# A change to a kernel

A Trainium2 kernel in raw Bass. Each change is traced through the code before it is run; then its result is given, and at the end why.

## The inputs

From the reference program:

~~~python
kernel_name = 'mk_adj_ffn_d2_adj_r2_c61b6f'
~~~

The reference program's inputs, by name, type and shape:

~~~text
x: float32 [128, 64, 128]
adj: float32 [128, 64, 64]
L0_gnn_epsilon: float32 []
L0_gnn_W1: float32 [128, 512]
L0_gnn_b1: float32 [512]
L0_gnn_rms_weight: float32 [512]
L0_gnn_W2: float32 [512, 128]
L0_gnn_b2: float32 [128]
L0_ffn_W1: float32 [128, 512]
L0_ffn_b1: float32 [512]
L0_ffn_Wg: float32 [512, 8]
L0_ffn_bg: float32 [8]
L0_ffn_Wd: float32 [8, 512, 128]
L0_ffn_bd: float32 [8, 128]
L1_gnn_W: float32 [128, 128]
L1_gnn_b: float32 [128]
L1_ffn_Wr: float32 [128, 8]
L1_ffn_br: float32 [8]
L1_ffn_W1: float32 [8, 128, 256]
L1_ffn_b1: float32 [8, 256]
L1_ffn_W2: float32 [8, 256, 128]
L1_ffn_b2: float32 [8, 128]
L1_ffn_gamma: float32 [128]
L1_ffn_beta: float32 [128]
~~~

## The kernel

This version passes the check below. Parts that the changes do not touch are left out, as marked.

~~~python
from contextlib import ExitStack
import concourse.bass as bass
from concourse import mybir
F32 = mybir.dt.float32
F16 = mybir.dt.float16
I32 = mybir.dt.int32
U32 = mybir.dt.uint32
ALU = mybir.AluOpType
ACT = mybir.ActivationFunctionType
AX = mybir.AxisListType
P = 128
GRAPHS, NODES, D = 128, 64, 128
HID = 512
EXPERTS = 8
FF = 256
TOKENS = GRAPHS * NODES
TILES = TOKENS // P
PER = 4
GROUPS = TILES // PER
WIDE = PER * P
CH = HID // P
# ... lines 22 to 28 stand in the diff
RMS_EPS = 1e-6
CAPACITY = float(-(-TOKENS * 5 // (4 * EXPERTS)))
BATCHES = (TILES + EXPERTS + PER - 1) // PER
# ... lines 32 to 34 left out
REGION = EXPERTS * STRIDE + (BLOCKS - TILES) * P
class Group:
    LIMIT = GROUPS
    def __init__(self, i, off):
        self.i, self.off = i, off
        self.parity = off % 2
        self.half = i + off // 2
        self.n = i * 2 + off
    def plus(self, k):
        return type(self)(self.i, self.off + k)
    def live(self):
        return not isinstance(self.n, int) or 0 <= self.n < self.LIMIT
    def tile(self, t):
        return self.n * PER + t
# ... lines 49 to 52 left out
def reached(eng, sem, count):
    if not isinstance(count, int) or count > 0:
        eng.wait_ge(sem, count)
def over_groups(eng, body, lead, tail, kind=Group, ahead=1):
    pairs = (kind.LIMIT - lead - ahead) // 2
    for n in range(lead):
        body(kind(0, n))
    with eng.Fori(0, pairs) as i:
        body(kind(i, lead))
        body(kind(i, lead + 1))
    for n in range(lead + 2 * pairs, kind.LIMIT + tail):
        body(kind(0, n))
def build(nc, x_in, adj_in, eps_in, gw1_in, gb1_in, rms_in, gw2_in, gb2_in, fw1_in, fb1_in, wg_in,
# ... lines 66 to 72 left out
    class Carve:
        def __init__(self, tensor):
            self.tensor, self.at = tensor, 0
        def take(self, *shape, dt=F32):
            n = 1
            for s in shape:
                n *= s
            words = n if dt == F32 else n // 2
            v = self.tensor[:, self.at:self.at + words]
            self.at += words
            if dt == F16:
                v = v.bitcast(F16)
            if len(shape) == 2:
                v = v.rearrange("p (a b) -> p a b", b=shape[1])
            if len(shape) == 3:
                v = v.rearrange("p (a b c) -> p a b c", b=shape[1], c=shape[2])
            return v
    with ctx:
        X = sb("X", [P, TILES, D])
        XN3 = sb("XN3", [P, TILES, D])
        ROWS_IN = nc.dram_tensor("rows_in", (REGION, D), F32)
# ... lines 94 to 98 left out
        FW1 = [sb(f"FW1{s}", [P, HID], F16) for s in "HL"]
        NWT = [sb(f"NWT{s}", [P, D], F16) for s in "HL"]
        PIECE = 512
        L1_PIECE = EXPERTS
        PIECES = L1_PIECE + EXPERTS
        WEXP = sb("WEXP", [P, PIECES, 2 * PIECE + D], F16)
        W1_AT, W2_AT = (0, PIECE), (FF, PIECE + FF)
# ... lines 106 to 112 stand in the diff
            n_rows += n
        BROW = sb("BROW", [2, n_rows], F16)
        ROWS_A = row_at["nb"]
        ROWSCALE = sb("ROWSCALE", [2, 1])
        def brow(k, a, n):
            return BROW[0:2, row_at[k] + a:row_at[k] + a + n]
        IDENT = sb("IDENT", [P, P])
# ... lines 120 to 122 left out
        ONES16 = sb("ONES16", [P, P], F16)
        BEFORE16 = sb("BEFORE16", [P, P], F16)
# ... lines 125 to 128 left out
        POS = sb("POS", [P, TILES], U32)
# ... lines 130 to 132 left out
        RIOTA = sb("RIOTA", [P, EXPERTS])
# ... lines 134 to 137 left out
        FB1 = sb("FB1", [P, CH])
        FB1R = sb("FB1R", [CH, P])
        BGB = sb("BGB", [P, EXPERTS])
# ... lines 141 to 152 left out
        WORK = sb("WORK", [P, WORK_WORDS])
        PS = ctx.enter_context(nc.psum_tensor("PS", [P, 8, 512], F32))
# ... lines 155 to 157 left out
        S_GW2 = near.take(CH, D)
        late = Carve(SLOT3[:])
        S_FW1 = late.take(HID)
# ... lines 161 to 171 stand in the diff
        A_GH = [a2.take(WIDE, dt=F16) for _ in range(2)]
        A_GL = [a2.take(WIDE, dt=F16) for _ in range(2)]
        A_SS = [a2.take(1) for _ in range(2)]
# ... lines 175 to 179 left out
        A_RSTD = [a2.take(PER) for _ in range(2)]
        hidden_at = a2.at
        A_H = [a2.take(HID) for _ in range(4)]
# ... lines 183 to 217 stand in the diff
        PROB_SUM = b.take(TILES, 1)
        s_x = Carve(XN3[:, :, :].rearrange("p a b -> p (a b)"))
# ... lines 220 to 223 left out
        S_HL = [s_x.take(CH, WIDE, dt=F16) for _ in range(2)]
        assert s_x.at <= TILES * D
# ... lines 226 to 232 stand in the diff
        C_Y = [c.take(PER, D) for _ in range(2)]
        C_XN = c.take(PER, D)
# ... lines 235 to 252 left out
        D_NB = d.take(PER)
# ... lines 254 to 265 left out
        w_near, w_late = sem("weights_near"), sem("weights_late")
# ... lines 267 to 269 left out
        prep_hi, prep_done, transposed = sem("weights_hi_ready"), sem("weights_ready"), sem("weights_transposed")
        piece_scaled, piece_lo = sem("piece_scaled"), sem("piece_lo_ready")
        load = [sem("load_even"), sem("load_odd")]
        store = [sem("store_even"), sem("store_odd")]
        A = {k: sem("A_" + k) for k in (
            "mv", "veps", "rstd", "xn", "xn_hi", "xn_lo",
            "offd", "deg", "dis",
            "adjT", "adj_hi", "adj_lo",
            "agg", "agg_hi", "agg_lo",
            "h", "sq", "seps", "rs", "norm",
            "silu", "hT", "hT_hi", "hT_lo",
            "y", "x1")}
        B = {k: sem("B_" + k) for k in (
            "mv", "veps", "rstd", "nb", "xn", "xT", "xT_hi", "xT_lo",
            "h", "gelu", "logits", "lg", "step", "onehot", "rank", "pos")}
        zeroed, scattered, cleared = sem("B_zeroed"), sem("B_scattered"), sem("B_cleared")
        T = {k: sem("T_" + k) for k in ("ends", "tails", "step", "numbers", "rows", "table", "places", "z", "exp", "prob")}
        S = {k: sem("S_" + k) for k in (
            "xT", "xT_hi", "xT_lo", "h", "gelu", "h_hi", "h_lo", "y", "out")}
# ... lines 289 to 319 left out
        def _(sp):
# ... lines 321 to 335 left out
            def late_weights():
                sp.wait_ge(buffers_clear, 3)
                for dst, src in ((S_FW1, fw1_in), (S_WG, wg_in.rearrange("(c p) e -> p c e", p=P)), (S_NW, nw_in),
                                 (FB1R[:], fb1_in.rearrange("(c p) -> c p", p=P)), (BGB[:], bg_in.partition_broadcast(P)),
                                 (BR[:], br_in.partition_broadcast(P)), (GAMMA[:], gamma_in.partition_broadcast(P)),
                                 (BETA[:], beta_in.partition_broadcast(P)), (WR[:], wr_in),
# ... lines 342 to 350 stand in the diff
            def l1_expert_weights():
                sp.dma_start(S_EXP[:, L1_PIECE:, 0:FF], ew1_in.rearrange("e d f -> d e f")).then_inc(w_experts_l1, 16)
# ... lines 353 to 356 left out
            sp.wait_ge(zeroed, 1)
# ... lines 358 to 374 left out
            def s_load(q):
                rows = block_numbers(q, 1, REGION // P - 1)
# ... lines 377 to 414 left out
        def _(pool):
# ... lines 416 to 447 left out
            def ln_power(g, k, sems):
                power(NORM[k]["rs"], NORM[k]["ve"], sems["veps"], g.n + 1, sems["rstd"], PER)
            def a_rstd(g):
                power(A_RSTD[g.parity], A_VE[g.parity], A["veps"], g.n + 1, A["rstd"], PER)
            def a_offd(g):
                pool.wait_ge(load[g.parity], g.half * 48 + 48)
                reached(pool, A["deg"], g.n)
                nc.gpsimd.tensor_tensor(A_OFF, A_ADJ[g.parity], NOTI[:, :].unsqueeze(1).broadcast_to([P, PER, P]), ALU.mult).then_inc(A["offd"], 1)
            def a_xlo(g):
                j = g.parity
                pool.wait_ge(A["xn_hi"], g.n + 1)
                pool.wait_ge(A["xn"], g.n + 1)
                reached(pool, A["agg"], g.n - 1)
                nc.gpsimd.tensor_tensor(A_XL[j], A_XN[j], A_XH[j], ALU.subtract).then_inc(A["xn_lo"], 1)
# ... lines 462 to 467 stand in the diff
                        n = g.tile(t)
                        power(A_RS[t % 2], A_SE[t % 2], A["seps"], n + 1, A["rs"], 1)
# ... lines 470 to 483 stand in the diff
                                        ALU.subtract).then_inc(piece_lo, 1)
            a_offd(Group(0, 0))
            a_rstd(Group(0, 0))
# ... lines 487 to 505 stand in the diff
                    n = g.tile(t)
                    nc.gpsimd.indirect_dma_start(out=C_Y[g.parity][:, t], out_offset=None, in_=ROWS_OUT[:, :],
                                                 in_offset=bass.IndirectOffsetOnAxis(ap=POS[:, n:n + 1], axis=0)).then_inc(gathered[g.parity], 16)
# ... lines 509 to 542 left out
        def _(act):
# ... lines 544 to 558 left out
            def late_rows_hi():
                nc.scalar.activation(M_ROWB, S_ROWB, ACT.Copy, scale=ROWSCALE[:, 0:1]).then_inc(prep_hi, 1)
                nc.scalar.activation(EBIAS[:], S_EB, ACT.Copy, scale=SCALE).then_inc(prep_hi, 1)
# ... lines 562 to 567 left out
            def adj_hi(g):
                act.wait_ge(A["adjT"], g.n + 1)
                nc.scalar.activation(ADJH[:, bass.ds(g.n * PER, PER), :], PS[:, 0, :].rearrange("p (a b) -> p a b", b=P), ACT.Copy).then_inc(A["adj_hi"], 1)
            def xn_hi(g):
                act.wait_ge(A["xn"], g.n + 1)
                reached(act, A["agg"], g.n - 1)
                nc.scalar.activation(A_XH[g.parity], A_XN[g.parity], ACT.Copy).then_inc(A["xn_hi"], 1)
# ... lines 575 to 581 stand in the diff
                        n = g.tile(t)
                        act.wait_ge(A["h"], n + 1)
                        reached(act, A["rs"], n - 1)
                        reached(act, A["sq"], n - 1)
                        nc.scalar.activation(A_JUNK[t % 2], PS[:, 2 + t % 2, :], ACT.Square, scale=UNSCALE * HID ** -0.5,
                                             accum_out=A_SS[t % 2]).then_inc(A["sq"], 1)
                    if t == 0 and g.plus(1).live():
                        adj_hi(g.plus(1))
                    g1, t1 = behind(g, t, 1)
                    g2, t2 = behind(g, t, 2)
                    if g2.live():
                        n = g2.tile(t2)
                        act.wait_ge(A["hT"], n + 1)
                        reached(act, A["y"], n - 1)
                        nc.scalar.activation(A_HH[t2 % 2], PS[:, 4 + t2 % 2, :].rearrange("p (a b) -> p a b", b=P), ACT.Copy).then_inc(A["hT_hi"], 1)
                    if t == 0 and g.plus(1).live():
                        xn_hi(g.plus(1))
                    if t == 1 and g.plus(-1).live():
                        piece(g.plus(-1))
                    if g1.live():
                        n = g1.tile(t1)
                        act.wait_ge(A["norm"], n + 1)
# ... lines 604 to 652 stand in the diff
                act.wait_ge(S["xT"], q.n + 1)
                reached(act, S["h"], (q.n - 1) * CH)
                nc.scalar.activation(S_XH[q.parity], PS[:, 0, :], ACT.Copy).then_inc(S["xT_hi"], 1)
            def s_gelu(q, c):
                act.wait_ge(S["h"], q.n * CH + c + 1)
                reached(act, S["h_lo"], q.n * CH - CH + c + 1)
                nc.scalar.activation(S_H[:, c], PS[:, 1 + c, :], ACT.Gelu, bias=FB1[:, c:c + 1], scale=UNSCALE).then_inc(S["gelu"], 1)
# ... lines 660 to 710 left out
            def d_norm(g):
# ... lines 712 to 715 left out
                for t in range(PER):
                    last = nc.scalar.activation(D_NORM[g.parity][:, t], PS[:, 4 + g.parity, t * D:(t + 1) * D], ACT.Identity,
                                                bias=D_NB[:, t:t + 1], scale=NORM["D"]["rs"][:, t:t + 1])
# ... lines 719 to 732 left out
        def _(dve):
            def split_rows(dst, staged, masked):
                return nc.vector.scalar_tensor_tensor(dst, staged, SCALE, masked, ALU.mult, ALU.subtract)
            def near_lo():
# ... lines 737 to 742 left out
                nc.vector.tensor_tensor(EPSL[:], EPSI, EPSH[:], ALU.subtract).then_inc(prep_done, 1)
                dve.wait_ge(prep_hi, 1)
                split_rows(BROW[:, 0:ROWS_A], S_ROWA, M_ROWA)
                for n, (dst, src) in enumerate(((GW1, S_GW1), (GW2, S_GW2))):
                    dve.wait_ge(prep_hi, n + 2)
                    nc.vector.scalar_tensor_tensor(dst[1][:], src, SCALE, dst[0][:], ALU.mult, ALU.subtract).then_inc(prep_done, 1)
            def late_lo():
# ... lines 750 to 766 stand in the diff
                dve.drain()
                for t in range(PER):
                    last = nc.vector.bn_aggr(mv[:, t], st[:, t])
                last.then_inc(s_mv, 1)
                dve.wait_ge(s_mv, at)
                nc.vector.tensor_scalar(ve, mv[:, :, 1], LN_EPS, None, ALU.add).then_inc(s_ve, 1)
# ... lines 773 to 778 left out
            def ln_stats(g, k, sems):
                statistics(x_tile(g), NORM[k]["st"], NORM[k]["mv"], NORM[k]["ve"], sems["mv"], sems["veps"], g.n + 1)
            def ln_shift(k, at, sems):
                dve.wait_ge(sems["rstd"], at)
                nc.vector.scalar_tensor_tensor(NORM[k]["nb"], NORM[k]["mv"][:, :, 0], -1.0, NORM[k]["rs"], ALU.mult, ALU.mult).then_inc(sems["nb"], 1)
            def a_stats(g):
                dve.wait_ge(load[g.parity], g.half * 48 + 48)
                statistics(x_tile(g), A_STATS[g.parity], A_MV[g.parity], A_VE[g.parity], A["mv"], A["veps"], g.n + 1)
# ... lines 787 to 791 left out
                normalise(lambda t: A_XN[j][:, t], x_tile(g), A_MV[j], A_RSTD[j], A["xn"])
            def a_deg(g):
                dve.wait_ge(A["offd"], g.n + 1)
                nc.vector.tensor_reduce(DEG[:, bass.ds(g.n * PER, PER)], A_OFF, AX.X, ALU.add).then_inc(A["deg"], 1)
            def a_adjlo(g):
                dve.wait_ge(A["adj_hi"], g.n + 1)
                s = bass.ds(g.n * PER, PER)
                nc.vector.tensor_tensor(ADJL[:, s, :], PS[:, 0, :].rearrange("p (a b) -> p a b", b=P), ADJH[:, s, :], ALU.subtract).then_inc(A["adj_lo"], 1)
# ... lines 800 to 806 stand in the diff
                    g1, t1 = behind(g, t, 1)
# ... lines 808 to 813 stand in the diff
                        reached(dve, A["hT"], n - 3)
                        nc.vector.scalar_tensor_tensor(A_H[t1], PS[:, 2 + t1 % 2, :], A_RS[t1 % 2][:, 0:1], RMSW[:],
                                                       ALU.mult, ALU.mult).then_inc(A["norm"], 1)
                    if t == 2 and g.plus(2).live():
                        a_stats(g.plus(2))
                    if g.live():
                        dve.wait_ge(A["sq"], g.tile(t) + 1)
                        nc.vector.tensor_scalar(A_SE[t % 2], A_SS[t % 2], RMS_EPS, None, ALU.add).then_inc(A["seps"], 1)
                    if t == 3 and up.live():
                        a_agglo(up)
                    if t == 1 and up.live():
                        a_adjlo(up)
                    if g2.live():
                        n = g2.tile(t2)
                        dve.wait_ge(A["hT_hi"], n + 1)
                        reached(dve, A["y"], n - 1)
# ... lines 830 to 849 stand in the diff
            dve.wait_ge(const_done, 1)
            nc.vector.tensor_scalar(HALVES[:, 0:1], LANE[:], float(NODES), None, ALU.is_lt)
            nc.vector.tensor_scalar(HALVES[:, 1:2], LANE[:], float(NODES), None, ALU.is_ge)
            nc.vector.tensor_scalar(ROWSCALE[:], IDENT[0:2, 1:2], SCALE, None, ALU.mult).then_inc(row_scale, 1)
            a_adjlo(g0)
            a_xn(g0)
            a_deg(g0)
# ... lines 857 to 921 stand in the diff
                ins.then_inc(T["step"], 1)
                dve.wait_ge(T["step"], step[0])
# ... lines 924 to 964 left out
                nc.vector.tensor_tensor(S_XL[q.parity], PS[:, 0, :], S_XH[q.parity], ALU.subtract).then_inc(S["xT_lo"], 1)
# ... lines 966 to 1001 left out
                nc.vector.tensor_tensor(C_XL, PS[:, 0, :], C_XH, ALU.subtract).then_inc(C["xT_lo"], 1)
# ... lines 1003 to 1023 left out
                nc.vector.tensor_tensor(ADJL[:, s, :], PS[:, 1, :].rearrange("p (a b) -> p a b", b=P), ADJH[:, s, :], ALU.subtract).then_inc(E["xT_lo"], 1)
# ... lines 1025 to 1117 left out
                nc.vector.scalar_tensor_tensor(D_NB, NORM["D"]["mv"][:, :, 0], -1.0, NORM["D"]["rs"], ALU.mult, ALU.mult).then_inc(DD["nb"], 1)
# ... lines 1119 to 1121 left out
            def d_body(g):
                for t in range(PER):
                    g2, t2 = behind(g, t, 2)
                    a2, ta2 = behind(g, t, -2)
# ... lines 1126 to 1141 left out
        def _(pe):
            pe.wait_ge(const_done, 1)
            def product(dst, lhs, rhs, start=True, stop=True):
                nc.tensor.matmul(dst, lhs[0], rhs[0], start=start, stop=False)
                nc.tensor.matmul(dst, lhs[0], rhs[1], start=False, stop=False)
# ... lines 1147 to 1153 stand in the diff
            def a_aggregate(g):
# ... lines 1155 to 1163 stand in the diff
                    product(dst, lhs, adj, stop=False)
                    last = product(dst, lhs, (EPSH[:], EPSL[:]), start=False)
# ... lines 1166 to 1187 stand in the diff
                        nc.tensor.matmul(dst, ONE2[:], brow("gb1", 0, HID), start=True, stop=False)
                        product(dst, (A_GH[g.parity][:, s], A_GL[g.parity][:, s]), (GW1[0][:], GW1[1][:]), start=False).then_inc(A["h"], 1)
                    if t == 0 and up.live():
                        a_transpose(up)
                    if g2.live():
                        n = g2.tile(t2)
                        pe.wait_ge(A["silu"], n + 1)
                        reached(pe, A["hT_lo"], n - 1)
                        for c in range(CH):
                            last = nc.tensor.transpose(PS[:, 4 + t2 % 2, c * P:(c + 1) * P], A_H[t2][:, c * P:(c + 1) * P], IDENT[:])
                        last.then_inc(A["hT"], 1)
                    if g3.live():
# ... lines 1200 to 1267 stand in the diff
            nc.tensor.matmul(PS[:, 6, 0:2 * P], ONES[:], T_DIAG.rearrange("p a b -> p (a b)"), start=True, stop=True).then_inc(T["rows"], 1)
            def s_transpose(q):
# ... lines 1270 to 1289 left out
            def s_body(q):
                up = q.plus(1)
# ... lines 1292 to 1318 left out
                    nc.tensor.matmul(dst, ONE2[:], brow("nb", 0, D), start=True, stop=False)
# ... lines 1320 to 1349 left out
            nc.tensor.matmul(PS[:, 0, 0:EXPERTS], MEANT[:], WR[:], start=True, stop=True).then_inc(R["logits"], 1)
# ... lines 1351 to 1355 left out
            nc.tensor.matmul(PS[:, 2, 0:TOPK * P], ONES[:], R_DIAG[:, 0:TOPK].rearrange("p a b -> p (a b)"), start=True, stop=True).then_inc(R["rows"], 1)
            pe.wait_ge(R["diagonal"], 2)
            nc.tensor.matmul(PS[:, 5, 0:TOPK * P], ONES[:], R_DIAG[:, TOPK:].rearrange("p a b -> p (a b)"), start=True, stop=True).then_inc(R["rows"], 1)
# ... lines 1359 to 1426 left out
~~~

## The check

Each version is built for the chip and then run in the instruction-level simulator with its race detector on. The run must end, and the outputs must be finite and agree with the reference within bounds. A version can fail by a data race, a semaphore race, a deadlock, NaN or inf, wrong values, a read of memory that it has not written, or a refusal by the build. The simulator fills memory that was never written with NaN and refuses most reads of bytes that still belong to an earlier tile. The race detector takes semaphore waits and drains, with what follows from them, as order. Queue order serves between TensorE's matmuls and transposes, except in the row-tile case below; on another engine it does not order a compute instruction's write after an earlier compute instruction's read, whatever the distance. It also counts as data races, when nothing orders them, two engines on one PSUM bank and 32-partition quadrant, reads included; two matmuls from different row tiles of one tiling mode into one bank and quadrant; and two Pool instructions in which different Q7 cores both read or both write the same 16 partitions, the cores being counted from each operand's start partition. A wait on an engine's compute instruction covers its earlier compute instructions. Most reads of SBUF or PSUM bytes last written under another tensor's name are refused, padding included.

## Change 1, to the kernel above

~~~diff
--- before.py
+++ after.py
@@ -22,7 +22,8 @@
 FCH = FF // P
 TOPK = 2
 LO_ROW = 32
-WORK_WORDS = 11520
+WORK_WORDS = 12032
+LAG = 5
 SCALE = 64.0
 UNSCALE = 1.0 / SCALE
 LN_EPS = 1e-5
@@ -106,7 +107,7 @@
         assert PIECES == GROUPS and PIECE == 2 * FF == WIDE
         EBIAS = sb("EBIAS", [P, FF + D], F16)
         CHOSEN = sb("CHOSEN", [P, TILES, 2 * TOPK], F16)
-        ROWS = dict(gb1=HID, gb2=D, nb=D, bd=EXPERTS * D)
+        ROWS = dict(gb1=HID, gb2=D, nb=D)
         row_at, n_rows = {}, 0
         for k, n in ROWS.items():
             row_at[k] = n_rows
@@ -161,11 +162,30 @@
         S_WG = late.take(CH, EXPERTS)
         S_NW = late.take(D)
         S_EB = late.take(FF + D)
+        b = Carve(WORK[:, :])
+        NORM = {"B": dict(st=b.take(PER, 6), mv=b.take(PER, 2), ve=b.take(PER), rs=b.take(PER), nb=b.take(PER))}
+        B_XH = b.take(WIDE, dt=F16)
+        B_XL = b.take(WIDE, dt=F16)
+        rows_at = b.at
+        B_H = b.take(CH, WIDE)
+        LOGITS = b.take(TILES, EXPERTS)
+        LOGIT_MAX = b.take(PER, 1)
+        FIRST = b.take(PER, 1)
+        MARK = b.take(PER, EXPERTS)
+        PLACE = b.take(PER, EXPERTS)
+        ONEHOT = [b.take(PER + 1, EXPERTS, dt=F16) for _ in range(2)]
+        PLACES = b.take(TILES)
+        ZERO = b.take(D)
+        AFTER_B = b.at
+        late_rows = Carve(WORK[:, rows_at:])
+        n_late = D + EXPERTS * D
+        S_ROWB = late_rows.take(n_late)[0:2, :]
+        M_ROWB = late_rows.take(n_late, dt=F16)[0:2, :]
         WORK_A = WORK_WORDS - 3 * WIDE
         a = Carve(WORK[:, WORK_A:])
         A_ADJ = [a.take(PER, P) for _ in range(2)]
         A_OFF = a.take(PER, P)
-        a2 = Carve(WORK[:, 0:WORK_A])
+        a2 = Carve(WORK[:, AFTER_B:WORK_A])
         A_XN = [a2.take(PER, D) for _ in range(2)]
         A_XH = [a2.take(PER, D, dt=F16) for _ in range(2)]
         A_XL = [a2.take(PER, D, dt=F16) for _ in range(2)]
@@ -183,35 +203,21 @@
         A_HH = [a2.take(CH, P, dt=F16) for _ in range(2)]
         A_HL = [a2.take(CH, P, dt=F16) for _ in range(2)]
         A_JUNK = [a2.take(HID, dt=F16) for _ in range(2)]
-        rows = Carve(WORK[:, hidden_at:])
+        rows = Carve(WORK[:, AFTER_B + hidden_at:])
         S_ROWA = rows.take(ROWS_A)[0:2, :]
         M_ROWA = rows.take(ROWS_A, dt=F16)[0:2, :]
         EPSI = rows.take(P)
-        S_ROWB = a2.take(n_rows - ROWS_A)[0:2, :]
-        M_ROWB = a2.take(n_rows - ROWS_A, dt=F16)[0:2, :]
-        assert a2.at <= WORK_A
-        b = Carve(WORK[:, :])
-        NORM = {"B": dict(st=b.take(PER, 6), mv=b.take(PER, 2), ve=b.take(PER), rs=b.take(PER), nb=b.take(PER))}
-        B_XH = b.take(WIDE, dt=F16)
-        B_XL = b.take(WIDE, dt=F16)
-        B_H = b.take(CH, WIDE)
-        LOGITS = b.take(TILES, EXPERTS)
-        LOGIT_MAX = b.take(PER, 1)
-        FIRST = b.take(PER, 1)
-        MARK = b.take(PER, EXPERTS)
-        PLACE = b.take(PER, EXPERTS)
-        ONEHOT = [b.take(PER + 1, EXPERTS, dt=F16) for _ in range(2)]
+        assert AFTER_B + a2.at <= WORK_A
+        b = Carve(WORK[:, AFTER_B:])
         T_COUNT, T_BLOCKS, T_MASK = b.take(EXPERTS), b.take(EXPERTS), b.take(EXPERTS)
         T_FULL = b.take(EXPERTS, ROWS_OF)
         T_SUM = [b.take(2 * EXPERTS) for _ in range(2)]
         T_NUMBERS = b.take(2)
         T_BEFORE = b.take(1)
         T_DIAG = b.take(2, P)
-        PLACES = b.take(TILES)
         T_MOVE = b.take(EXPERTS)
         T_OVER = b.take(TILES, EXPERTS)
         T_PLACE = b.take(TILES)
-        ZERO = b.take(D)
         PROB_MAX = b.take(TILES, 1)
         PROB_Z = b.take(TILES, EXPERTS)
         PROB_E = b.take(TILES, EXPERTS)
@@ -226,7 +232,7 @@
         S_XH = [b.take(WIDE, dt=F16) for _ in range(2)]
         S_XL = [b.take(WIDE, dt=F16) for _ in range(2)]
         S_W = [b.take(2 * PIECE + D, dt=F16) for _ in range(PER)]
-        assert b.at <= WORK_WORDS
+        assert AFTER_B + b.at <= WORK_WORDS
         c = Carve(WORK[:, :])
         for k in ("C", "E"):
             NORM[k] = dict(st=c.take(PER, 6), mv=c.take(PER, 2), ve=c.take(PER), rs=c.take(PER), nb=c.take(PER))
@@ -342,9 +348,8 @@
                                  (S_EB[0:EXPERTS, 0:FF], eb1_in), (S_EB[0:EXPERTS, FF:FF + D], eb2_in),
                                  (S_EB[LO_ROW:LO_ROW + EXPERTS, 0:FF], eb1_in), (S_EB[LO_ROW:LO_ROW + EXPERTS, FF:FF + D], eb2_in)):
                     sp.dma_start(dst, src).then_inc(w_late, 16)
-                for name, src in (("nb", nb_in), ("bd", bd_in.rearrange("e d -> (e d)"))):
-                    at = row_at[name] - ROWS_A
-                    sp.dma_start(S_ROWB[:, at:at + ROWS[name]], src.partition_broadcast(2)).then_inc(w_late, 16)
+                for at, n, src in ((0, D, nb_in), (D, EXPERTS * D, bd_in.rearrange("e d -> (e d)"))):
+                    sp.dma_start(S_ROWB[:, at:at + n], src.partition_broadcast(2)).then_inc(w_late, 16)
                 for c in range(CH):
                     sp.dma_start(S_EXP[:, 0:EXPERTS, c * D:(c + 1) * D],
                                  wd_in.rearrange("e (c p) d -> c p e d", p=P)[c]).then_inc(w_experts_l0, 16)
@@ -462,6 +467,11 @@
             def a_deg(g):
                 pool.wait_ge(A["deg"], g.n + 1)
                 nc.gpsimd.tensor_tensor(DIS[:, bass.ds(g.n * PER, PER)], DEG[:, bass.ds(g.n * PER, PER)], NEGH[:, 0:PER], ALU.pow).then_inc(A["dis"], 1)
+            def b_scatter(g, t):
+                pool.wait_ge(B["pos"], g.n + 1)
+                n = g.tile(t)
+                nc.gpsimd.indirect_dma_start(out=ROWS_IN[:, :], out_offset=bass.IndirectOffsetOnAxis(ap=POS[:, n:n + 1], axis=0),
+                                             in_=XN3[:, n, :], in_offset=None).then_inc(scattered, 16)
             def a_body(g):
                 for t in range(PER):
                     if g.live():
@@ -470,14 +480,16 @@
                     if t == 0 and g.plus(1).live():
                         a_xlo(g.plus(1))
                         a_offd(g.plus(1))
+                    if t == 1 and g.plus(-2).live():
+                        ln_power(g.plus(-2), "B", B)
                     if t == 2 and g.plus(2).live():
                         a_rstd(g.plus(2))
                     if t == 3 and g.plus(1).live():
                         a_deg(g.plus(1))
-                    if isinstance(g.n, int) and g.n == GROUPS and t == 0:
-                        ln_power(Group(0, 0), "B", B)
                     if t == 1 and g.plus(-1).live():
                         piece_lo_part(g.plus(-1))
+                    if g.plus(-LAG).live():
+                        b_scatter(g.plus(-LAG), t)
             def piece_lo_part(g):
                 pool.wait_ge(piece_scaled, g.n + 1)
                 nc.gpsimd.tensor_tensor(WEXP[:, bass.ds(g.n, 1), PIECE:2 * PIECE], S_EXP[:, bass.ds(g.n, 1), :], WEXP[:, bass.ds(g.n, 1), 0:PIECE],
@@ -487,19 +499,8 @@
             a_xlo(Group(0, 0))
             a_deg(Group(0, 0))
             a_rstd(Group(0, 1))
-            over_groups(pool, a_body, 2, 1)
-            def b_scatter(g):
-                pool.wait_ge(B["pos"], g.n + 1)
-                for t in range(PER):
-                    n = g.tile(t)
-                    nc.gpsimd.indirect_dma_start(out=ROWS_IN[:, :], out_offset=bass.IndirectOffsetOnAxis(ap=POS[:, n:n + 1], axis=0),
-                                                 in_=XN3[:, n, :], in_offset=None).then_inc(scattered, 16)
-            for n in range(1, 3):
-                ln_power(Group(0, n), "B", B)
-            for n in range(GROUPS):
-                if n + 3 < GROUPS:
-                    ln_power(Group(0, n + 3), "B", B)
-                b_scatter(Group(0, n))
+            for n in range(GROUPS + LAG):
+                a_body(Group(0, n))
             def c_gather(g):
                 reached(pool, C["x2"], g.n - 1)
                 for t in range(PER):
@@ -575,7 +576,25 @@
             def agg_hi(g):
                 act.wait_ge(A["agg"], g.n + 1)
                 reached(act, A["h"], g.tile(-4))
-                nc.scalar.activation(A_GH[g.parity], PS[:, 1, :], ACT.Copy).then_inc(A["agg_hi"], 1)
+                nc.scalar.activation(A_GH[g.parity], PS[:, 0, :], ACT.Copy).then_inc(A["agg_hi"], 1)
+            def ln_normalise(dst, src, k, at, sems):
+                act.wait_ge(sems["nb"], at)
+                for t in range(PER):
+                    last = nc.scalar.activation(dst(t), src(t), ACT.Identity, bias=NORM[k]["nb"][:, t:t + 1], scale=NORM[k]["rs"][:, t:t + 1])
+                last.then_inc(sems["xn"], 1)
+            def tile_of(tensor, g):
+                return lambda t: tensor[:, bass.ds(g.n * PER + t, 1), :].rearrange("p a b -> p (a b)")
+            def b_norm(g):
+                act.wait_ge(piece_lo, g.n + 1)
+                ln_normalise(tile_of(XN3, g), tile_of(X, g), "B", g.n + 1, B)
+            def b_x_hi(g):
+                act.wait_ge(B["xT"], g.n + 1)
+                reached(act, B["h"], g.n * CH)
+                nc.scalar.activation(B_XH, PS[:, 7, :], ACT.Copy).then_inc(B["xT_hi"], 1)
+            def b_gelu(g, c):
+                act.wait_ge(B["h"], g.n * CH + c + 1)
+                reached(act, B["logits"], g.n)
+                nc.scalar.activation(B_H[:, c], PS[:, 1, :], ACT.Gelu, bias=FB1[:, c:c + 1], scale=UNSCALE).then_inc(B["gelu"], 1)
             def a_body(g):
                 for t in range(PER):
                     if g.live():
@@ -604,49 +623,24 @@
                         nc.scalar.activation(A_H[t1], A_H[t1], ACT.Silu).then_inc(A["silu"], 1)
                     if t == 2 and g.plus(1).live():
                         agg_hi(g.plus(1))
-                if isinstance(g.n, int) and g.n == GROUPS - 1:
+                    if t == 2 and g.plus(-2).live():
+                        b_norm(g.plus(-2))
+                    if t == 0 and g.plus(-4).live():
+                        b_gelu(g.plus(-4), CH - 1)
+                    if t > 0 and g.plus(-3).live():
+                        b_gelu(g.plus(-3), t - 1)
+                    if t == 0 and g.plus(-3).live():
+                        b_x_hi(g.plus(-3))
+                if g.n == 1:
                     late_hi()
+                    late_rows_hi()
+                    act.wait_ge(prep_done, 4)
             adj_hi(Group(0, 0))
             xn_hi(Group(0, 0))
             near_hi()
             agg_hi(Group(0, 0))
-            over_groups(act, a_body, 2, 1)
-            def ln_normalise(dst, src, k, at, sems):
-                act.wait_ge(sems["nb"], at)
-                for t in range(PER):
-                    last = nc.scalar.activation(dst(t), src(t), ACT.Identity, bias=NORM[k]["nb"][:, t:t + 1], scale=NORM[k]["rs"][:, t:t + 1])
-                last.then_inc(sems["xn"], 1)
-            def tile_of(tensor, g):
-                return lambda t: tensor[:, bass.ds(g.n * PER + t, 1), :].rearrange("p a b -> p (a b)")
-            def b_norm(g):
-                ln_normalise(tile_of(XN3, g), tile_of(X, g), "B", g.n + 1, B)
-            def b_x_hi(g):
-                act.wait_ge(B["xT"], g.n + 1)
-                reached(act, B["h"], g.n * CH)
-                nc.scalar.activation(B_XH, PS[:, 4, :], ACT.Copy).then_inc(B["xT_hi"], 1)
-            def b_gelu(g, c):
-                act.wait_ge(B["h"], g.n * CH + c + 1)
-                reached(act, B["logits"], g.n)
-                nc.scalar.activation(B_H[:, c], PS[:, 5 + c % 2, :], ACT.Gelu, bias=FB1[:, c:c + 1], scale=UNSCALE).then_inc(B["gelu"], 1)
-            def b_body(g):
-                if g.plus(1).live():
-                    for c in range(CH):
-                        b_gelu(g.plus(1), c)
-                if g.plus(2).live():
-                    b_x_hi(g.plus(2))
-                if g.plus(3).live():
-                    b_norm(g.plus(3))
-            act.wait_ge(piece_lo, PIECES)
-            b_norm(Group(0, 0))
-            late_rows_hi()
-            b_norm(Group(0, 1))
-            b_x_hi(Group(0, 0))
-            b_norm(Group(0, 2))
-            act.wait_ge(prep_done, 4)
-            for c in range(CH):
-                b_gelu(Group(0, 0), c)
-            b_x_hi(Group(0, 1))
-            over_groups(act, b_body, 2, 0, ahead=3)
+            for n in range(GROUPS + LAG):
+                a_body(Group(0, n))
             act.wait_ge(T["z"], 1)
             nc.scalar.activation(PROB_E, PROB_Z, ACT.Exp).then_inc(T["exp"], 1)
             def s_x_hi(q):
@@ -750,17 +744,18 @@
                 dve.wait_ge(prep_hi, 4)
                 nc.vector.scalar_tensor_tensor(FW1[1][:], S_FW1, SCALE, FW1[0][:], ALU.mult, ALU.subtract)
                 dve.wait_ge(transposed, 1)
-                nc.vector.tensor_copy(FB1[:], PS[:, 0, D:D + CH]).then_inc(prep_done, 1)
+                nc.vector.tensor_copy(FB1[:], PS[:, 7, D:D + CH]).then_inc(prep_done, 1)
             def late_rows_lo():
                 dve.wait_ge(prep_hi, 5)
-                split_rows(BROW[:, ROWS_A:], S_ROWB, M_ROWB)
+                split_rows(BROW[:, ROWS_A:], S_ROWB[:, 0:D], M_ROWB[:, 0:D])
+                split_rows(WEXP[0:2, 0:EXPERTS, 2 * PIECE:], S_ROWB[:, D:].rearrange("p (e d) -> p e d", d=D),
+                           M_ROWB[:, D:].rearrange("p (e d) -> p e d", d=D))
                 dve.wait_ge(prep_hi, 6)
                 rows = slice(LO_ROW, LO_ROW + EXPERTS)
                 nc.vector.scalar_tensor_tensor(EBIAS[rows, :], S_EB[rows, :], SCALE, EBIAS[rows, :], ALU.mult, ALU.subtract)
-                nc.vector.tensor_scalar(NWT[0][:], PS[:, 0, 0:D], SCALE, None, ALU.mult)
+                nc.vector.tensor_scalar(NWT[0][:], PS[:, 7, 0:D], SCALE, None, ALU.mult)
                 dve.drain()
-                nc.vector.tensor_copy(WEXP[0:2, 0:EXPERTS, 2 * PIECE:], brow("bd", 0, EXPERTS * D).rearrange("p (e d) -> p e d", d=D))
-                nc.vector.scalar_tensor_tensor(NWT[1][:], PS[:, 0, 0:D], SCALE, NWT[0][:], ALU.mult, ALU.subtract).then_inc(prep_done, 1)
+                nc.vector.scalar_tensor_tensor(NWT[1][:], PS[:, 7, 0:D], SCALE, NWT[0][:], ALU.mult, ALU.subtract).then_inc(prep_done, 1)
             def statistics(tiles, st, mv, ve, s_mv, s_ve, at):
                 for t in range(PER):
                     nc.vector.bn_stats(st[:, t], tiles(t))
@@ -800,7 +795,44 @@
             def a_agglo(g):
                 dve.wait_ge(A["agg_hi"], g.n + 1)
                 reached(dve, A["h"], g.tile(-4))
-                nc.vector.tensor_tensor(A_GL[g.parity], PS[:, 1, :], A_GH[g.parity], ALU.subtract).then_inc(A["agg_lo"], 1)
+                nc.vector.tensor_tensor(A_GL[g.parity], PS[:, 0, :], A_GH[g.parity], ALU.subtract).then_inc(A["agg_lo"], 1)
+            def b_stats(g):
+                dve.wait_ge(A["x1"], g.n + 1)
+                reached(dve, B["xn"], g.n)
+                ln_stats(g, "B", B)
+            def b_xlo(g):
+                dve.wait_ge(B["xT_hi"], g.n + 1)
+                reached(dve, B["h"], g.n * CH)
+                nc.vector.tensor_tensor(B_XL, PS[:, 7, :], B_XH, ALU.subtract).then_inc(B["xT_lo"], 1)
+            wide = [P, PER, EXPERTS]
+            STEPS = 6
+            def b_step(g, k, ins):
+                ins.then_inc(B["step"], 1)
+                dve.wait_ge(prep_done, 4)
+                dve.wait_ge(B["step"], g.n * STEPS + k)
+            def b_pick(g):
+                lg = LOGITS[:, bass.ds(g.n * PER, PER), :]
+                oh = ONEHOT[g.parity]
+                dve.wait_ge(B["logits"], g.n + 1)
+                nc.vector.tensor_tensor(lg, PS[:, 7, 0:PER * EXPERTS].rearrange("p (a b) -> p a b", b=EXPERTS),
+                                        BGB[:, :].unsqueeze(1).broadcast_to(wide), ALU.add).then_inc(B["lg"], 1)
+                dve.wait_ge(prep_done, 4)
+                dve.wait_ge(B["lg"], g.n + 1)
+                b_step(g, 1, nc.vector.tensor_reduce(LOGIT_MAX[:, :, 0], lg, AX.X, ALU.max))
+                b_step(g, 2, nc.vector.tensor_tensor(MARK, lg, LOGIT_MAX.broadcast_to(wide), ALU.is_ge))
+                b_step(g, 3, nc.vector.tensor_tensor(MARK, MARK, RIOTA[:, :].unsqueeze(1).broadcast_to(wide), ALU.mult))
+                b_step(g, 4, nc.vector.tensor_reduce(FIRST[:, :, 0], MARK, AX.X, ALU.max))
+                nc.vector.tensor_tensor(oh[:, 1:], MARK, FIRST.broadcast_to(wide), ALU.is_equal).then_inc(B["onehot"], 1)
+                dve.wait_ge(B["onehot"], g.n + 2)
+                reached(dve, B["rank"], g.n)
+                with nc.allow_low_precision("whole numbers up to 512"):
+                    nc.vector.tensor_reduce(ONEHOT[1 - g.parity][:, 0], oh.rearrange("p t e -> p e t"), AX.X, ALU.add)
+            def b_place(g):
+                dve.wait_ge(B["rank"], g.n + 1)
+                b_step(g, 5, nc.vector.tensor_tensor(PLACE, ONEHOT[g.parity][:, 1:], PS[:, 7, 0:PER * EXPERTS].rearrange("p (a b) -> p a b", b=EXPERTS), ALU.mult))
+                at = bass.ds(g.n * PER, PER)
+                b_step(g, 6, nc.vector.tensor_reduce(PLACES[:, at], PLACE, AX.X, ALU.add))
+                nc.vector.tensor_copy(POS[:, at], PLACES[:, at]).then_inc(B["pos"], 1)
             def a_body(g):
                 up = g.plus(1)
                 for t in range(PER):
@@ -808,6 +840,8 @@
                     g2, t2 = behind(g, t, 2)
                     if t == 0 and up.live():
                         a_xn(up)
+                    if t == 3 and g.plus(-1).live():
+                        a_out(g.plus(-1))
                     if g1.live():
                         n = g1.tile(t1)
                         dve.wait_ge(A["rs"], n + 1)
@@ -830,20 +864,23 @@
                         nc.vector.tensor_tensor(A_HL[t2 % 2], PS[:, 4 + t2 % 2, :].rearrange("p (a b) -> p a b", b=P), A_HH[t2 % 2], ALU.subtract).then_inc(A["hT_lo"], 1)
                     if t == 1 and up.live():
                         a_deg(up)
-                    if t == 3 and g.plus(-1).live():
-                        a_out(g.plus(-1))
-                    if isinstance(g.n, int) and g.n == GROUPS and t == 0:
-                        dve.wait_ge(A["agg"], GROUPS)
-                        dve.wait_ge(A["x1"], 1)
-                        ln_stats(g0, "B", B)
-                    if isinstance(g.n, int) and g.n == GROUPS and t == 2:
-                        ln_shift("B", 1, B)
-                if isinstance(g.n, int) and g.n == GROUPS - 1:
+                    if t == 0 and g.plus(-2).live():
+                        b_stats(g.plus(-2))
+                    if t == 0 and g.plus(-3).live():
+                        b_xlo(g.plus(-3))
+                    if t == 1 and g.plus(-4).live():
+                        b_pick(g.plus(-4))
+                    if t == 2 and g.plus(-2).live():
+                        ln_shift("B", g.n - 1, B)
+                    if t == 3 and g.plus(-4).live():
+                        b_place(g.plus(-4))
+                if g.n == 1:
                     late_lo()
+                    late_rows_lo()
             def a_out(g):
                 dve.wait_ge(A["y"], g.tile(PER))
                 s = bass.ds(g.n * PER, PER)
-                nc.vector.scalar_tensor_tensor(X[:, s, :], PS[:, 6 + g.parity, :].rearrange("p (a b) -> p a b", b=D), UNSCALE, X[:, s, :],
+                nc.vector.scalar_tensor_tensor(X[:, s, :], PS[:, 6, :].rearrange("p (a b) -> p a b", b=D), UNSCALE, X[:, s, :],
                                                ALU.mult, ALU.add).then_inc(A["x1"], 1)
             g0 = Group(0, 0)
             a_stats(g0)
@@ -857,65 +894,10 @@
             near_lo()
             a_stats(g0.plus(1))
             a_agglo(g0)
-            over_groups(dve, a_body, 2, 1)
-            def b_stats(g):
-                dve.wait_ge(A["x1"], GROUPS)
-                reached(dve, B["xn"], g.n)
-                ln_stats(g, "B", B)
-            def b_xlo(g):
-                dve.wait_ge(B["xT_hi"], g.n + 1)
-                reached(dve, B["h"], g.n * CH)
-                nc.vector.tensor_tensor(B_XL, PS[:, 4, :], B_XH, ALU.subtract).then_inc(B["xT_lo"], 1)
-            wide = [P, PER, EXPERTS]
-            STEPS = 6
-            def b_step(g, k, ins):
-                ins.then_inc(B["step"], 1)
-                dve.wait_ge(prep_done, 4)
-                dve.wait_ge(B["step"], g.n * STEPS + k)
-            def b_pick(g):
-                lg = LOGITS[:, bass.ds(g.n * PER, PER), :]
-                oh = ONEHOT[g.parity]
-                dve.wait_ge(B["logits"], g.n + 1)
-                nc.vector.tensor_tensor(lg, PS[:, 1, 0:PER * EXPERTS].rearrange("p (a b) -> p a b", b=EXPERTS),
-                                        BGB[:, :].unsqueeze(1).broadcast_to(wide), ALU.add).then_inc(B["lg"], 1)
-                dve.wait_ge(prep_done, 4)
-                dve.wait_ge(B["lg"], g.n + 1)
-                b_step(g, 1, nc.vector.tensor_reduce(LOGIT_MAX[:, :, 0], lg, AX.X, ALU.max))
-                b_step(g, 2, nc.vector.tensor_tensor(MARK, lg, LOGIT_MAX.broadcast_to(wide), ALU.is_ge))
-                b_step(g, 3, nc.vector.tensor_tensor(MARK, MARK, RIOTA[:, :].unsqueeze(1).broadcast_to(wide), ALU.mult))
-                b_step(g, 4, nc.vector.tensor_reduce(FIRST[:, :, 0], MARK, AX.X, ALU.max))
-                nc.vector.tensor_tensor(oh[:, 1:], MARK, FIRST.broadcast_to(wide), ALU.is_equal).then_inc(B["onehot"], 1)
-                dve.wait_ge(B["onehot"], g.n + 2)
-                reached(dve, B["rank"], g.n)
-                with nc.allow_low_precision("whole numbers up to 512"):
-                    nc.vector.tensor_reduce(ONEHOT[1 - g.parity][:, 0], oh.rearrange("p t e -> p e t"), AX.X, ALU.add)
-            def b_place(g):
-                dve.wait_ge(B["rank"], g.n + 1)
-                b_step(g, 5, nc.vector.tensor_tensor(PLACE, ONEHOT[g.parity][:, 1:], PS[:, 7, 0:PER * EXPERTS].rearrange("p (a b) -> p a b", b=EXPERTS), ALU.mult))
-                at = bass.ds(g.n * PER, PER)
-                b_step(g, 6, nc.vector.tensor_reduce(PLACES[:, at], PLACE, AX.X, ALU.add))
-                nc.vector.tensor_copy(POS[:, at], PLACES[:, at]).then_inc(B["pos"], 1)
-            def b_body(g):
-                if g.live():
-                    b_pick(g)
-                if g.plus(2).live():
-                    b_xlo(g.plus(2))
-                if g.plus(3).live():
-                    b_stats(g.plus(3))
-                if g.live():
-                    b_place(g)
-                if g.plus(3).live():
-                    ln_shift("B", g.n + 4, B)
             nc.vector.memset(ZERO, 0.0).then_inc(zeroed, 1)
             nc.vector.tensor_scalar(ONEHOT[0][:, 0], EXPERT_ROW[:], 1.0 / P, None, ALU.mult).then_inc(B["onehot"], 1)
-            b_stats(g0.plus(1))
-            ln_shift("B", 2, B)
-            b_xlo(g0)
-            b_stats(g0.plus(2))
-            ln_shift("B", 3, B)
-            late_rows_lo()
-            b_xlo(g0.plus(1))
-            over_groups(dve, b_body, 2, 0, ahead=3)
+            for n in range(GROUPS + LAG):
+                a_body(Group(0, n))
             step = [0]
             def table(ins):
                 step[0] += 1
@@ -1147,7 +1129,7 @@
                 return nc.tensor.matmul(dst, lhs[1], rhs[0], start=False, stop=stop)
             def a_transpose(g):
                 pe.wait_ge(load[g.parity], g.half * 48 + 48)
-                reached(pe, A["adj_lo"], g.n)
+                reached(pe, A["agg_lo"], g.n)
                 for t in range(PER):
                     last = nc.tensor.transpose(PS[:, 0, t * P:(t + 1) * P], A_ADJ[g.parity][:, t], IDENT[:])
                 last.then_inc(A["adjT"], 1)
@@ -1155,9 +1137,8 @@
                 j = g.parity
                 pe.wait_ge(A["adj_lo"], g.n + 1)
                 pe.wait_ge(A["xn_lo"], g.n + 1)
-                reached(pe, A["agg_lo"], g.n)
-                for t in range(PER):
-                    dst = PS[:, 1, t * P:(t + 1) * P]
+                for t in range(PER):
+                    dst = PS[:, 0, t * P:(t + 1) * P]
                     lhs = (A_XH[j][:, t], A_XL[j][:, t])
                     at = bass.ds(g.n * PER + t, 1)
                     adj = (ADJH[:, at, :].rearrange("p a b -> p (a b)"), ADJL[:, at, :].rearrange("p a b -> p (a b)"))
@@ -1166,22 +1147,56 @@
                 last.then_inc(A["agg"], 1)
             def late_transposes():
                 pe.wait_ge(w_late, LATE)
-                pe.wait_ge(A["adj_lo"], GROUPS)
-                nc.tensor.transpose(PS[:, 0, 0:D], S_NW, IDENT[:])
-                nc.tensor.transpose(PS[:, 0, D:D + CH], FB1R[:], IDENT[0:CH, 0:CH]).then_inc(transposed, 1)
+                nc.tensor.transpose(PS[:, 7, 0:D], S_NW, IDENT[:])
+                nc.tensor.transpose(PS[:, 7, D:D + CH], FB1R[:], IDENT[0:CH, 0:CH]).then_inc(transposed, 1)
+            def four_transposes(bank, src, out_sem):
+                for t in range(PER):
+                    last = nc.tensor.transpose(PS[:, bank, t * P:(t + 1) * P], src(t), IDENT[:])
+                last.then_inc(out_sem, 1)
+            def b_transpose(g):
+                pe.wait_ge(B["xn"], g.n + 1)
+                reached(pe, B["pos"], g.n - 2)
+                four_transposes(7, lambda t: XN3[:, bass.ds(g.n * PER + t, 1), :].rearrange("p a b -> p (a b)"), B["xT"])
+            def b_hidden(g, c):
+                pe.wait_ge(B["xT_lo"], g.n + 1)
+                reached(pe, B["gelu"], g.n * CH + c)
+                s = slice(c * P, (c + 1) * P)
+                product(PS[:, 1, :], (FW1[0][:, s], FW1[1][:, s]), (B_XH, B_XL)).then_inc(B["h"], 1)
+            def b_logits(g):
+                pe.wait_ge(B["gelu"], g.n * CH + CH)
+                if g.plus(1).live():
+                    pe.wait_ge(B["xT_lo"], g.n + 2)
+                for t in range(PER):
+                    s = slice(t * P, (t + 1) * P)
+                    for c in range(CH):
+                        last = nc.tensor.matmul(PS[:, 7, t * EXPERTS:(t + 1) * EXPERTS], B_H[:, c, s], S_WG[:, c],
+                                                start=(c == 0), stop=(c == CH - 1))
+                last.then_inc(B["logits"], 1)
+            def b_rank(g):
+                pe.wait_ge(B["onehot"], g.n + 2)
+                oh = ONEHOT[g.parity]
+                nc.tensor.matmul(PS[:, 7, 0:PER * EXPERTS], BEFORE16[:], oh[:, 1:].rearrange("p t e -> p (t e)"), start=True, stop=False)
+                for t in range(PER):
+                    last = nc.tensor.matmul(PS[:, 7, t * EXPERTS:PER * EXPERTS], ONES16[:], oh[:, t:t + 1].broadcast_to([P, PER - t, EXPERTS]),
+                                            start=False, stop=(t == PER - 1))
+                last.then_inc(B["rank"], 1)
             def a_body(g):
                 up = g.plus(1)
                 for t in range(PER):
                     g2, t2 = behind(g, t, 2)
                     g3, t3 = behind(g, t, 3)
+                    if t == 0 and g.plus(-4).live():
+                        b_hidden(g.plus(-4), CH - 1)
+                    if t == 1 and g.plus(-4).live():
+                        b_logits(g.plus(-4))
+                    if t > 0 and g.plus(-3).live():
+                        b_hidden(g.plus(-3), t - 1)
                     if t == 2 and up.live():
                         a_aggregate(up)
                     if g.live():
                         n = g.tile(t)
                         if t == 0:
                             pe.wait_ge(A["agg_lo"], g.n + 1)
-                            if isinstance(g.n, int) and g.n == GROUPS - 1:
-                                late_transposes()
                         reached(pe, A["norm"], n - 1)
                         dst = PS[:, 2 + t % 2, :]
                         s = slice(t * P, (t + 1) * P)
@@ -1200,68 +1215,26 @@
                         n = g3.tile(t3)
                         pe.wait_ge(A["hT_lo"], n + 1)
                         if t3 == 0:
-                            reached(pe, A["x1"], g3.n - 1)
-                        dst = PS[:, 6 + g3.parity, t3 * D:(t3 + 1) * D]
+                            reached(pe, A["x1"], g3.n)
+                        dst = PS[:, 6, t3 * D:(t3 + 1) * D]
                         nc.tensor.matmul(dst, ONE2[:], brow("gb2", 0, D), start=True, stop=False)
                         for c in range(CH):
                             last = product(dst, (A_HH[t3 % 2][:, c], A_HL[t3 % 2][:, c]), (GW2[0][:, c], GW2[1][:, c]), start=False, stop=(c == CH - 1))
                         last.then_inc(A["y"], 1)
+                    if t == 2 and g.plus(-4).live():
+                        b_rank(g.plus(-4))
+                    if t == 3 and g.plus(-2).live():
+                        b_transpose(g.plus(-2))
+                if g.n == 1:
+                    late_transposes()
+                    pe.wait_ge(prep_done, 5)
             g0 = Group(0, 0)
             a_transpose(g0)
             pe.wait_ge(prep_done, 1)
             a_aggregate(g0)
             pe.wait_ge(prep_done, 3)
-            over_groups(pe, a_body, 2, 1)
-            def four_transposes(bank, src, out_sem):
-                for t in range(PER):
-                    last = nc.tensor.transpose(PS[:, bank, t * P:(t + 1) * P], src(t), IDENT[:])
-                last.then_inc(out_sem, 1)
-            def b_transpose(g):
-                pe.wait_ge(B["xn"], g.n + 1)
-                reached(pe, B["xT_lo"], g.n)
-                four_transposes(4, lambda t: XN3[:, bass.ds(g.n * PER + t, 1), :].rearrange("p a b -> p (a b)"), B["xT"])
-            def b_hidden(g, c):
-                pe.wait_ge(B["xT_lo"], g.n + 1)
-                reached(pe, B["gelu"], g.n * CH + c - 1)
-                s = slice(c * P, (c + 1) * P)
-                product(PS[:, 5 + c % 2, :], (FW1[0][:, s], FW1[1][:, s]), (B_XH, B_XL)).then_inc(B["h"], 1)
-            def b_logits(g):
-                pe.wait_ge(B["gelu"], g.n * CH + CH)
-                reached(pe, B["lg"], g.n)
-                for t in range(PER):
-                    s = slice(t * P, (t + 1) * P)
-                    for c in range(CH):
-                        last = nc.tensor.matmul(PS[:, 1, t * EXPERTS:(t + 1) * EXPERTS], B_H[:, c, s], S_WG[:, c],
-                                                start=(c == 0), stop=(c == CH - 1))
-                last.then_inc(B["logits"], 1)
-            def b_rank(g):
-                pe.wait_ge(B["onehot"], g.n + 2)
-                reached(pe, B["pos"], g.n)
-                oh = ONEHOT[g.parity]
-                nc.tensor.matmul(PS[:, 7, 0:PER * EXPERTS], BEFORE16[:], oh[:, 1:].rearrange("p t e -> p (t e)"), start=True, stop=False)
-                for t in range(PER):
-                    last = nc.tensor.matmul(PS[:, 7, t * EXPERTS:PER * EXPERTS], ONES16[:], oh[:, t:t + 1].broadcast_to([P, PER - t, EXPERTS]),
-                                            start=False, stop=(t == PER - 1))
-                last.then_inc(B["rank"], 1)
-            def b_body(g):
-                if g.live():
-                    b_logits(g)
-                if g.plus(1).live():
-                    for c in range(CH):
-                        b_hidden(g.plus(1), c)
-                if g.plus(2).live():
-                    b_transpose(g.plus(2))
-                if g.live():
-                    b_rank(g)
-            pe.wait_ge(A["hT_lo"], TILES)
-            b_transpose(g0)
-            pe.wait_ge(prep_done, 4)
-            pe.wait_ge(A["x1"], GROUPS)
-            for c in range(CH):
-                b_hidden(g0, c)
-            b_transpose(g0.plus(1))
-            for n in range(GROUPS):
-                b_body(Group(0, n))
+            for n in range(GROUPS + LAG):
+                a_body(Group(0, n))
             pe.wait_ge(B["pos"], GROUPS)
             nc.tensor.matmul(PS[:, 7, 0:EXPERTS], ONES16[:], ONEHOT[GROUPS % 2][:, 0], start=True, stop=True).then_inc(T["ends"], 1)
             pe.wait_ge(T["numbers"], 1)
~~~

### Trace

1. Hunks in order.
   - Constants: `WORK_WORDS` becomes 12032, `LAG = 5`; `ROWS` loses `bd`.
   - WORK carve: B buffers go to the front, A and later buffers to `AFTER_B`; `S_ROWB`/`M_ROWB` overlay `B_H`.
   - SP: late row DMAs no longer take their offsets from `row_at`; the values, 0 and D, stay.
   - Pool: `b_scatter(g, t)` and `ln_power` for B move into `a_body`, over 21 groups.
   - Act: `agg_hi` reads bank 0; `b_norm`, `b_x_hi` (bank 7) and `b_gelu` (bank 1) move into `a_body`; late work at n = 1.
   - DVE: FB1/NWT are read from bank 7, `split_rows` writes into WEXP, `a_agglo` uses bank 0, B stages are merged, `a_out` uses bank 6.
   - PE: adjacency and aggregate share bank 0, y uses bank 6, hidden B uses bank 1, and xT, logits and rank share bank 7.

2. Space. `AFTER_B` = 44 + 512 + 2048 + 512 + 4 + 4 + 32 + 32 + 40 + 64 + 128 = 3420 words. The A part is near 6740, giving about 10160 against `WORK_A` = 10496. Late rows take 1152 + 576 = 1728 words from 556 on, ending at 2284, inside `B_H`, which ends at 2604. WORK grows by 2 KiB and BROW shrinks by 1024 fp16, also 2 KiB. Net growth is nil.

3. Bank 0. `a_transpose(g)` waits `reached(pe, A["agg_lo"], g.n)`, so the previous aggregate has been read by DVE, and DVE had waited `agg_hi`. `a_aggregate` waits `adj_lo` g+1, and `a_adjlo` waited `adj_hi`. For g = 1: agg_lo 1, then adjT 2, adj_hi 2, adj_lo 2, aggregate. Both readers are behind every overwrite.

4. Bank 6. PE starts group g3 only after `reached(pe, A["x1"], g3.n)`. In body 4 at t = 3 the first tile of group 4 needs x1 = 4, which is `a_out(3)`. DVE issues that at body 4, t = 3, now ahead of the norm work, and it needs y = 16, which PE issued at t = 2. No cycle arises and the bank is drained first.

5. Bank 1. `b_hidden(g, c)` waits `gelu` ≥ 4g + c, so every earlier tile in that bank has been evacuated. `B_H` overwrite: `b_gelu(g, c)` waits logits ≥ g. In body n, logits(n-4) precedes gelu(n-3, 0)'s need of logits n-3, and PE issues it at t = 1 before hidden(n-3, 0). This is consistent.

6. Late weights at n = 1. `near_lo` gives prep_done 3, `late_lo` 4, `late_rows_lo` 5. PE waits 5, Act waits 4. Bank 7 holds NW and FB1 from `late_transposes`; PE's wait for 5 covers both DVE readers before the first `b_transpose` in body 2. S_ROWB in `B_H` is read before the first gelu in body 4. The SP order around `late_weights` is left out, so its progress rests on unseen lines.

7. XN3 overlay. `b_norm(g)` waits `piece_lo` g+1. Piece g is 512 words and XN3 tiles 4g..4g+3 are also 512 words. If the pieces sit slot by slot there, the wait matches; the layout line of `S_EXP` is left out.

8. Bank 7 sequence in PE body n. At t = 1, logits(n-4); at t = 2, rank(n-4); at t = 3, transpose(n-2). Logits after transpose(n-3): `b_logits` waits `xT_lo` (n-4)+2 = n-2, so `b_xlo(n-3)` is done and, behind it, `xT_hi`. Rank after logits: it waits onehot ≥ n-2, which DVE raises in `b_pick(n-4)` after `lg` read the bank. Those two handovers are covered.

9. Third handover: does transpose(n-2) wait for the reader of rank(n-4)? The reader is `b_place(n-4)`, whose step 5 multiplies by `PS[:, 7, 0:PER * EXPERTS]`; it raises `pos` to n-3. The transpose, with g = n-2, has `reached(pe, B["pos"], g.n - 2)`, a count of n-4. That value is already reached by place(n-5). For n = 4 the count is 0 and `reached` emits no wait at all; for n = 10 it waits 6 while place(6) raises 7; for n = 17, the last transpose (g = 15), it waits 13 while place(13) raises 14.

10. Could another wait supply the order? `B["xn"]` ≥ g+1: Act's `b_norm(n-2)` depends on `nb` from `ln_shift` in DVE body n, t = 2, which precedes `b_place(n-4)` at t = 3. The other PE waits at t = 3 are xT_lo ≥ n-2, which DVE raises at t = 0, gelu, norm of tile 4n+1, silu of 4n+1, hT_lo of 4n, and x1 ≥ n. DVE produces norm and hT_lo at t = 2, and x1 from `a_out(n-1)` at the head of t = 3. `b_place` sits at the tail of t = 3, after `a_agglo` and the hT_lo of tile 4n+1. None of these covers the place read.

11. In body 4, then, PE may write `PS[:, 7, 0:512]` with transpose(2) while DVE multiplies columns 0:32 of that bank for place(0). Rank's increment orders the read after rank, but nothing orders the transpose after the read. The Trainium skill's PSUM page says a TensorE write and a VectorE read on one bank and quadrant must be kept apart by semaphore, as the chip does not arbitrate. The bytes overlap too, so a late reader would take transposed activations for ranks.

12. ONEHOT and POS. DVE writes `ONEHOT[1 - parity][:, 0]` after `reached(dve, B["rank"], g.n)`, so the earlier rank's read is over; `b_scatter` waits pos ≥ g+1 before using POS. LAG 5 gives scatter(n-5) after place(n-5). These close.

13. Weighing. The shown operands look legal, the space fits and the printed waits form no cycle. The fault in steps 9 to 11 repeats in bodies 4 to 17 and needs no rare schedule, since the race detector judges by waits. Forecast: a data race on PSUM bank 7 between PE's `b_transpose(2)` and DVE's `b_place(0)`. Wrong ranks would be only a possible consequence behind it.

Verdict before the run: it fails with a data race (chance of passing: 6 in 100).

### Result

The version failed with a data race.

~~~text
PsumBankConflict: PSUM bank conflict (core 0): DVE READ(PS) and the earlier PE WRITE(PS) both use PSUM bank 7, partitions 0-31, and nothing orders them: the earlier instruction is PE instruction #597 and engine DVE is only synchronized with PE instructions through #580.
Prior Instruction I-9312 :  PE Matmult out=[dt.float32@PS_set+3968:[[4096, 128], [1, 128]]] in=[dt.float32@IDENT_set:[[128, 128], [1, 128]], dt.float32@XN3_set+1408:[[8192, 128], [1, 128]]] start_tensor_calc=True stop_tensor_calc=True is_transpose=True tile_size=(128, 128) tile_position=(0, 0)  update:S[B_xT]++1
Current Instruction I-5630 : DVE TensorTensor wait:S[B_rank]>=1 out=[dt.float32@WORK_set+3156:[[12032, 128], [1, 32]]] in=[dt.float16@WORK_set+6384:[[24064, 128], [1, 32]], dt.float32@PS_set+3584:[[4096, 128], [1, 32]]] op=AluOpType.mult  update:S[B_step]++1
~~~

## Trying a fix

Step 9 found it: PE #597 is the last transpose of `b_transpose(2)`, DVE's read is `b_place(0)`, synchronized only through #580. `g.n - 2` must be `g.n - 1`. `b_logits(15)` has the same slip: with no transpose in body 18, nothing orders it after `b_place(14)`; it needs `pos` 15.

~~~diff
--- before.py
+++ after.py
@@ -1156,5 +1156,5 @@
             def b_transpose(g):
                 pe.wait_ge(B["xn"], g.n + 1)
-                reached(pe, B["pos"], g.n - 2)
+                reached(pe, B["pos"], g.n - 1)
                 four_transposes(7, lambda t: XN3[:, bass.ds(g.n * PER + t, 1), :].rearrange("p a b -> p (a b)"), B["xT"])
             def b_hidden(g, c):
@@ -1167,4 +1167,5 @@
                 if g.plus(1).live():
                     pe.wait_ge(B["xT_lo"], g.n + 2)
+                reached(pe, B["pos"], g.n)
                 for t in range(PER):
                     s = slice(t * P, (t + 1) * P)
~~~

In body n the transpose now waits `pos` n-3, raised by `b_place(n-4)`. DVE reaches that place with only `h`, `hT` and `y` that PE issues before the transpose, so no cycle appears. The logits wait asks for a place of the preceding body. No buffer or count changes. The main risk is a fault that the first one hid, likely where scatters now start early beside the clearing of `ROWS_IN`, whose waits are left out. Chance of passing: 76 in 100.

The patched version passed the check.

The run confirms that the race is gone and nothing else fails; the patched version was not run on a chip. The two waits cure the printed gaps. They ask for slightly more than the bank needs: `pos` rises two DVE instructions after the read of bank 7, as it did for the old wait in `b_rank`, and those two instructions do not touch PSUM. For groups 1 to 14 the `b_logits` wait repeats what `xT_lo` ensured, and no run tested that hunk alone.

"only `h`, `hT` and `y`" is false: DVE also needs `adjT`, `agg`, `logits`, `rank` and the `xT` of the preceding group, all issued before the transpose. "No buffer or count changes" is false too: `g.n - 2` became `g.n - 1`. The worry over clearing `ROWS_IN` was a guess at left-out lines; the check raised nothing there.

## Why change 1 failed

The deciding rule, from the check and the Trainium skill's PSUM page, is that two engines on one bank and quadrant must be ordered. Before the change `b_rank` was PE's only B stage on bank 7 and waited `reached(pe, B["pos"], g.n)`, while transposes used bank 4 and logits bank 1.

A chip could give wrong results if the accesses meet in time or the transpose lands first: that page reports wrong reads on a collision.

The trace in hindsight. The forecast was right. Steps 9 to 11 decided it, naming the very pair and body in the message.

Step 8 is false where it gives `b_logits` the wait for `xT_lo` n-2 in every body. In body 19 group 15 has no live successor, so `b_logits` emits no such wait. Body 18 has no transpose either, so logits(15) follows rank(14) on the bank, a handover that the step does not list, and nothing orders it after the read in `b_place(14)`. The patched version closes this.

Step 6 is false in "the first gelu in body 4": `b_gelu(g.plus(-3), t - 1)` first runs in body 3 at t = 1. Its conclusion holds, since PE waits `prep_done` 5 before any `b_hidden`.

Step 1 is too broad in "A and later buffers to `AFTER_B`": the C carve stays at `WORK[:, :]`, and `A_ADJ` and `A_OFF` stay in the carve at `WORK_A`. Nothing in the forecast rests on it.

The unseen SP order in step 6 and `S_EXP` layout in step 7 were left open; the patched version shows that they raise no fault in the check.

To carry over. When several stages of a software pipeline are folded onto one PSUM bank, list the bank's users in issue order and check that each overwrite is ordered after every read of what the previous user left there, by its own wait or by what follows from another. Repeat this for the last trips, where a wait guarded by `live()` disappears.
